# A change to a kernel

A Trainium2 kernel in raw Bass. Each change is traced through the code before it is run; then its result is given, and at the end why.

## The inputs

From the reference program:

~~~python
kernel_name = 'mk_audio_tower_d2_tok_aud1d256_r4_f2f723'
~~~

The reference program's inputs, by name, type and shape:

~~~text
x: float32 [16, 4096]
L0_attn_Wq: float32 [64, 256]
L0_attn_Wkv: float32 [64, 512]
L0_attn_Wout: float32 [256, 64]
L0_attn_bout: float32 [64]
L0_attn_Wg: float32 [64, 256]
L0_attn_bg: float32 [256]
L0_attn_lq1: float32 [16]
L0_attn_lk1: float32 [16]
L0_attn_lq2: float32 [16]
L0_attn_lk2: float32 [16]
L0_attn_ln_gamma: float32 [32]
L0_attn_ln_beta: float32 [32]
L0_ffn_Wr: float32 [64, 8]
L0_ffn_br: float32 [8]
L0_ffn_W1: float32 [8, 64, 128]
L0_ffn_b1: float32 [8, 128]
L0_ffn_W2: float32 [8, 128, 64]
L0_ffn_b2: float32 [8, 64]
L0_ffn_gamma: float32 [64]
L0_ffn_beta: float32 [64]
L1_attn_Wk: float32 [64, 64]
L1_attn_bk: float32 [64]
L1_attn_Wq: float32 [64, 64]
L1_attn_bq: float32 [64]
L1_attn_Wv: float32 [64, 64]
L1_attn_bv: float32 [64]
L1_attn_Wr: float32 [64, 64]
L1_attn_br: float32 [64]
L1_ffn_sW1: float32 [64, 64]
L1_ffn_sb1: float32 [64]
L1_ffn_sW2: float32 [64, 128]
L1_ffn_sb2: float32 [128]
L1_ffn_sW3: float32 [128, 64]
L1_ffn_sb3: float32 [64]
L1_ffn_eW1: float32 [4, 64, 128]
L1_ffn_eb1: float32 [4, 128]
L1_ffn_eW2: float32 [4, 128, 64]
L1_ffn_eb2: float32 [4, 64]
L1_ffn_eW3: float32 [4, 64, 64]
L1_ffn_eb3: float32 [4, 64]
L1_ffn_gW: float32 [64, 4]
L1_ffn_gb: float32 [4]
~~~

## The kernel

This version passes the check below. Parts that the changes do not touch are left out, as marked.

~~~python
import math
from contextlib import ExitStack
import numpy as np
import concourse.bass as bass
from concourse import mybir
F32 = mybir.dt.float32
BF16 = mybir.dt.bfloat16
ALU = mybir.AluOpType
ACT = mybir.ActivationFunctionType
AX = mybir.AxisListType
B = 16
L = 4096
# ... lines 13 to 25 left out
VH = 32
# ... lines 27 to 60 left out
    def link(self, instruction):
        self.step(instruction)
        self.wait()
def shape_constants():
# ... lines 65 to 97 left out
    average = np.kron(np.eye(128 // VH), np.full((VH, VH), 1.0 / VH)).astype(np.float32)
# ... lines 99 to 106 left out
def build_tower(nc, x, k64, wout, bout, bg, lq1, lk1, lq2, lk2, ln_gamma, ln_beta,
# ... lines 108 to 111 left out
    NQKVG = 4 * 256
    NW1 = NE * FH
    NM1 = D + ME * MH + ME
    NK64 = NQKVG + NW1 + NM1
    KQ = TILES // 4
    with ExitStack() as ctx:
# ... lines 118 to 140 left out
        WS = sb("WS", [128, 3, NK64], BF16)
        WF = sb("WF", [128, NK64])
# ... lines 143 to 151 left out
        consts_in = sem("consts_in"); ident_in = sem("ident_in"); windows_in = sem("windows_in"); weights_in = sem("weights_in")
# ... lines 153 to 170 left out
        q_taken = sem("q_taken"); k_taken = sem("k_taken"); q_second = sem("q_second"); k_second = sem("k_second"); v_copied = sem("v_copied")
        q_parts = sem("q_parts"); k_parts = sem("k_parts")
        q_written = sem("q_written"); k_written = sem("k_written")
        stacks_in = [sem("stacks_in_even"), sem("stacks_in_odd")]
        scores_done = sem("scores_done"); maxes_taken = sem("maxes_taken")
        max_parts = sem("max_parts"); max_turned = sem("max_turned"); max_copied = sem("max_copied")
        max_rows_in = [sem("max_rows_in_first"), sem("max_rows_in_second")]
        scoresT_done = sem("scoresT_done"); exps_ready = sem("exps_ready")
        quad_done = sem("quad_done"); inv_ready = sem("inv_ready"); quad_scaled = sem("quad_scaled")
        heads_out = sem("heads_out");
        squares_taken = sem("squares_taken"); var_done = sem("var_done"); hrstd_ready = sem("hrstd_ready")
        head_normed = sem("head_normed"); gated = sem("gated"); wout_done = sem("wout_done")
        h_updated = sem("h_updated"); act_chain2 = sem("act_chain2"); act_logs = sem("act_logs")
        max_chain = sem("max_chain"); ones_made = sem("ones_made"); late_weights = sem("late_weights")
        one = ExitStack()
        with one:
            def sa(name, shape, dt=F32):
                return one.enter_context(nc.sbuf_tensor(name, shape, dt))
            W = sa("W", [128, TILES, 32])
            SW = sa("SW", [128, KQ, TP])
            TX = sa("TX", [128, 2, KQ, TP])
            TP2 = sa("TP2", [128, 2, KQ, TP])
            TG = sa("TG", [128, 2, KQ, TP])
            SQ = sa("SQ", [128, TILES, D])
            MG = sa("MG", [128, TILES, BINS])
            MZ = sa("MZ", [128, TILES, BINS])
            ML = sa("ML", [128, TILES, BINS])
            XC = sa("XC", [128, TILES, D])
            XS = sa("XS", [128, TILES, 3 * D], BF16)
            WM8 = sa("WM8", [128, 8])
            values_centered = sem("values_centered"); weights_first = sem("weights_first")
            block = one.enter_context(nc.Block("front"))
            @block.sync
            def _(sp):
                sp.wait_ge(windows_zeroed, 1)
                def src(offset, n, width):
                    return bass.AP(tensor=x.tensor, offset=offset, ap=[[HOP, n], [L, B], [1, width]])
                tiles = W[:].rearrange("p (b j) s -> p j b s", j=2)
                for lo, hi in ((0, 112), (112, LAST)):
                    sp.dma_start(tiles[1 + lo:1 + hi, 0, :, 0:TAPS], src(HOP * (1 + lo) - 1, hi - lo, TAPS)).then_inc(windows_in, 16)
                    sp.dma_start(tiles[lo:hi, 1, :, 0:TAPS], src(HOP * (TP + lo) - 1, hi - lo, TAPS)).then_inc(windows_in, 16)
                sp.dma_start(tiles[0:1, 0, :, 1:TAPS], src(0, 1, TAPS - 1)).then_inc(windows_in, 16)
                sp.dma_start(tiles[0:1, 0, :, 0:1], src(0, 1, 1), allow_slow_non_contiguous=True).then_inc(windows_in, 16)
                for half in (0, 64):
                    sp.dma_start(WF[half:half + 64, :], k64).then_inc(weights_in, 16)
                sp.dma_start(WO[:], wout.rearrange("(g p) n -> p g n", g=2)).then_inc(small_in, 16)
                sp.dma_start(BO[:], bass.AP(tensor=bout.tensor, offset=0, ap=[[0, 128], [1, D]])).then_inc(small_in, 16)
                for n, v in enumerate((lq1, lk1, lq2, lk2)):
                    sp.dma_start(LV[:, n, :], bass.AP(tensor=v.tensor, offset=0, ap=[[0, 128], [1, DH]])).then_inc(small_in, 16)
            @block.scalar
            def _(act):
                nc.scalar.preload_act_table_set("natural_log_exp_and_others")
                act.dma_start(ident[:], c_ident).then_inc(ident_in, 16)
                act.dma_start(taps[:], c_taps).then_inc(consts_in, 16)
                act.dma_start(shift[:], c_shift).then_inc(consts_in, 16)
                act.dma_start(dft[:], c_dft).then_inc(consts_in, 16)
                act.dma_start(average[:], c_average).then_inc(consts_in, 16)
                act.dma_start(BG[:], bg.rearrange("(g p) -> p g", g=2), allow_slow_non_contiguous=True).then_inc(small_in, 16)
                for n, v in enumerate((ln_gamma, ln_beta)):
                    act.dma_start(GB[:, n:n + 1], bass.AP(tensor=v.tensor, offset=0, ap=[[0, 4], [1, VH], [1, 1]]), allow_slow_non_contiguous=True).then_inc(small_in, 16)
                chain = Chain(act, act_chain)
# ... lines 232 to 239 stand in the diff
                    part = (slice(None), u, slice(4 * n, 4 * n + 4), slice(None))
                    chain.step(nc.scalar.activation(TG[part], TX[part], ACT.Square, bias=bias[:, 0:1]))
# ... lines 242 to 247 stand in the diff
                nc.scalar.copy(WS[:, 0, NQKVG:NK64], WF[:, NQKVG:NK64]).then_inc(weights_first, 1)
                halves = [slice(0, B), slice(B, TILES)]
                for n in range(2):
                    act.wait_ge(power_ready, n + 1)
                    nc.scalar.activation(MG[:, halves[n], :], SQ[:, halves[n], 0:BINS], ACT.Sqrt).then_inc(magnitude_ready, 1)
                for n in range(2):
                    act.wait_ge(excess_ready, n + 1)
                    nc.scalar.activation(MZ[:, halves[n], :], MZ[:, halves[n], :], ACT.Sigmoid).then_inc(mask_ready, 1)
                nc.scalar.preload_act_table_set("natural_log_exp_and_others")
                for n in range(2):
                    part = (slice(None), halves[n], slice(None))
                    act.wait_ge(gap_ready, n + 1)
                    chain.link(nc.scalar.activation(ML[part], ML[part], ACT.Abs))
                    chain.link(nc.scalar.activation(ML[part], ML[part], ACT.Exp, scale=-1.0))
                    nc.scalar.activation(ML[part], ML[part], ACT.Ln, bias=bias[:, 3:4]).then_inc(log_ready, 1)
                act.wait_ge(lam_products, 2)
                nc.scalar.activation(LS[:, 2:4], LS[:, 0:2], ACT.Exp).then_inc(lam_exps, 1)
                for n in range(2):
                    part = (slice(None), halves[n], slice(None))
                    act.wait_ge(centered, n + 1)
                    nc.scalar.activation(SQ[part], XC[part], ACT.Square).then_inc(csq_ready, 1)
                for n in range(2):
                    act.wait_ge(var_ready, n + 1)
                    chain.link(nc.scalar.activation(st[:, 2, halves[n]], st[:, 1, halves[n]], ACT.Ln, scale=1.0 / D, bias=bias[:, 2:3]))
                    nc.scalar.activation(st[:, 3, halves[n]], st[:, 2, halves[n]], ACT.Exp, scale=-0.5).then_inc(rstd_ready, 1)
                for n in range(2):
                    act.wait_ge(normed, n + 1)
                    nc.scalar.copy(XS[:, halves[n], D:2 * D], XC[:, halves[n], :]).then_inc(x1_ready, 1)
                for n in range(2):
                    act.wait_ge(rest_ready, n + 1)
                    nc.scalar.copy(XS[:, halves[n], 0:D], XC[:, halves[n], :]).then_inc(x2_ready, 1)
                for k in range(4):
                    act.wait_ge(x_turned, k + 1)
                    nc.scalar.copy(XT[:, 0, 1024 * k:1024 * k + 1024], bank_bf16(k)).then_inc(xt0_copied, 1)
            @block.gpsimd
            def _(pool):
                nc.gpsimd.memset(W[:], 0.0).then_inc(windows_zeroed, 1)
                for n, value in enumerate((-0.7, 1.3, EPS, 1.0)):
                    m = nc.gpsimd.memset(bias[:, n:n + 1], value)
                m.then_inc(consts_made, 1)
                pool.wait_ge(ident_in, 16)
                nc.gpsimd.tensor_copy(identb[:], ident[:]).then_inc(consts_made, 1)
                chain = Chain(pool, pool_chain)
                pool.wait_ge(weights_first, 1)
                part = slice(0, NQKVG)
                chain.link(nc.gpsimd.tensor_tensor(WR[:, part], WF[:, part], WS[:, 0, part], ALU.subtract))
                chain.link(nc.gpsimd.tensor_copy(WS[:, 1, part], WR[:, part]))
                nc.gpsimd.tensor_tensor(WS[0:64, 2, part], WR[0:64, part], WS[0:64, 1, part], ALU.subtract).then_inc(weights_split, 1)
                pool.wait_ge(weights_split, 1)
                nc.gpsimd.tensor_copy(WS[64:128, 2, part], WS[64:128, 0, part]).then_inc(weights_split, 1)
                pool.wait_ge(weights_split, 2)
                pool.wait_ge(small_in, 16 * 9)
                chain.step(nc.gpsimd.tensor_scalar(GB[:, 2:4], GB[:, 0:2], 1.0 - LAMBDA_INIT, None, ALU.mult))
            @block.tensor
            def _(pe):
                pe.wait_ge(ident_in, 16); pe.wait_ge(consts_in, 64)
                pe.wait_ge(windows_in, 16 * 6)
                for q in range(KQ):
                    t = nc.tensor.transpose(PS[:, q // 4, 128 * (q % 4):128 * (q % 4) + 128], W[:, 4 * q:4 * q + 4, :], ident[:])
                    if q % 4 == 3:
                        t.then_inc(windows_turned, 1)
                for n in range(2):
                    pe.wait_ge(windows_copied, 2 if n else 1)
                    for u in range(2):
                        value, slope = ((2 + u, 4 + u), (6 + u, u))[n]
                        rhs = SW[:, 4 * n:4 * n + 4, :]
                        nc.tensor.matmul(PS[:, value, :], taps[:, u, :], rhs, start=True, stop=True)
                        nc.tensor.matmul(PS[:, slope, :], taps[:, 2 + u, :], rhs, start=True, stop=True).then_inc(interpolated, 1)
                for q in range(KQ):
                    for u in range(2):
                        pe.wait_ge(kernels_ready, 2 * (q // 4) + u + 1)
                        t = nc.tensor.matmul(PS[:, 2 + q // 2, 128 * (2 * (q % 2) + u):128 * (2 * (q % 2) + u) + 128],
                                             TX[:, u, q, :], dft[:], start=True, stop=True)
                    if q % 2:
                        t.then_inc(spectrum_done, 1)
                pe.wait_ge(consts_made, 2)
                for kind in range(2):
                    for k in range(4):
                        if k % 2 == 0:
                            pe.wait_ge((x2_ready, x_split)[kind], k // 2 + 1)
                        for t in range(8):
                            m = nc.tensor.transpose(bank_bf16(4 * kind + k)[:, 128 * t:128 * t + 128],
                                                    XS[:, 8 * k + t, D * kind:D * kind + 128], identb[:])
                        m.then_inc(x_turned, 1)
# ... lines 332 to 342 stand in the diff
                    value, slope = ((2 + u, 4 + u), (6 + u, u))[n]
                    part = (slice(None), u, slice(4 * n, 4 * n + 4), slice(None))
# ... lines 345 to 350 stand in the diff
                    nc.vector.tensor_tensor(TX[part], TP2[part], TG[part], ALU.add).then_inc(kernels_ready, 1)
                vec.wait_ge(small_in, 16 * 9)
                for n in range(2):
                    chain.link(nc.vector.tensor_tensor(LV[:, 2 * n, :], LV[:, 2 * n, :], LV[:, 2 * n + 1, :], ALU.mult))
                    nc.vector.tensor_reduce(LS[:, n:n + 1], LV[:, 2 * n, :], AX.X, ALU.add).then_inc(lam_products, 1)
                halves = [slice(0, B), slice(B, TILES)]
                for n in range(2):
                    vec.wait_ge(squares_ready, 2 * n + 2)
                    nc.vector.tensor_tensor(SQ[:, halves[n], 1:BINS - 1], SQ[:, halves[n], 1:BINS - 1], SQ[:, halves[n], BINS:D], ALU.add).then_inc(power_ready, 1)
                def peak(n):
                    return st[:, 0, halves[n]].unsqueeze(2).broadcast_to([128, B, BINS])
                for n in range(2):
                    vec.wait_ge(magnitude_ready, n + 1)
                    chain.link(nc.vector.tensor_reduce(st[:, 0, halves[n]], MG[:, halves[n], :], AX.X, ALU.max))
                    nc.vector.scalar_tensor_tensor(out=MZ[:, halves[n], :], in0=peak(n), scalar=-0.12, in1=MG[:, halves[n], :], op0=ALU.mult, op1=ALU.add).then_inc(excess_ready, 1)
                for n in range(2):
                    part = (slice(None), halves[n], slice(None))
                    vec.wait_ge(mask_ready, n + 1)
                    chain.link(nc.vector.tensor_tensor(MG[part], MG[part], MZ[part], ALU.mult))
                    nc.vector.scalar_tensor_tensor(out=ML[part], in0=peak(n), scalar=-0.9, in1=MG[part], op0=ALU.mult, op1=ALU.add).then_inc(gap_ready, 1)
                    chain.step(nc.vector.scalar_tensor_tensor(out=MZ[part], in0=peak(n), scalar=0.9, in1=MG[part], op0=ALU.mult, op1=ALU.min))
                chain.wait()
                for n in range(2):
                    vec.wait_ge(log_ready, n + 1)
                    chain.step(nc.vector.tensor_tensor(H[:, halves[n], 0:BINS], MZ[:, halves[n], :], ML[:, halves[n], :], ALU.subtract))
                    chain.link(nc.vector.tensor_tensor(H[:, halves[n], BINS:D], MZ[:, halves[n], BINS - 2:0:-1], ML[:, halves[n], BINS - 2:0:-1], ALU.subtract))
                    chain.link(nc.vector.tensor_reduce(st[:, 0, halves[n]], H[:, halves[n], :], AX.X, ALU.add))
                    nc.vector.scalar_tensor_tensor(out=XC[:, halves[n], :], in0=st[:, 0, halves[n]].unsqueeze(2).broadcast_to([128, B, D]), scalar=-1.0 / D,
                                                   in1=H[:, halves[n], :], op0=ALU.mult, op1=ALU.add).then_inc(centered, 1)
                for n in range(2):
                    vec.wait_ge(csq_ready, n + 1)
                    nc.vector.tensor_reduce(st[:, 1, halves[n]], SQ[:, halves[n], :], AX.X, ALU.add).then_inc(var_ready, 1)
                for n in range(2):
                    vec.wait_ge(rstd_ready, n + 1)
                    nc.vector.tensor_tensor(XC[:, halves[n], :], XC[:, halves[n], :], st[:, 3, halves[n]].unsqueeze(2).broadcast_to([128, B, D]), ALU.mult).then_inc(normed, 1)
                for n in range(2):
                    part = (slice(None), halves[n], slice(None))
                    vec.wait_ge(x1_ready, n + 1)
                    nc.vector.tensor_tensor(XC[part], XC[part], XS[:, halves[n], D:2 * D], ALU.subtract).then_inc(rest_ready, 1)
                for n in range(2):
                    part = (slice(None), halves[n], slice(None))
                    vec.wait_ge(x2_ready, n + 1)
                    nc.vector.tensor_tensor(XS[:, halves[n], 2 * D:3 * D], XC[part], XS[:, halves[n], 0:D], ALU.subtract).then_inc(x_split, 1)
                vec.wait_ge(lam_exps, 1)
                chain.link(nc.vector.tensor_tensor(LS[:, 4:5], LS[:, 3:4], LS[:, 2:3], ALU.subtract))
                chain.link(nc.vector.tensor_scalar(LS[:, 5:6], LS[:, 4:5], -LAMBDA_INIT, None, ALU.add))
                for k in range(4):
                    vec.wait_ge(x_turned, 4 + k + 1)
                    nc.vector.tensor_copy(XT[:, 1, 1024 * k:1024 * k + 1024], bank_bf16(4 + k)).then_inc(xt1_copied, 1)
        with ExitStack() as two:
            def sa(name, shape, dt=F32):
                return two.enter_context(nc.sbuf_tensor(name, shape, dt))
            QP = [sa(f"QP{p}", [128, 2, 3, 2, NTP], BF16) for p in range(2)]
            QR = sa("QR", [128, 2, 2, NTP])
            QS = [sa(f"QS{p}", [STACK + MAXROWS, SH, NTP], BF16) for p in range(2)]
            KS = [sa(f"KS{p}", [STACK + MAXROWS, SH, NTP], BF16) for p in range(2)]
            NM = sa("NM", [128, SH, 2])
            NP = sa("NP", [128, 2, 2, 3, SH // 2], BF16)
            NR = sa("NR", [128, 2, SH // 2])
            MT = [sa(f"MT{g}", [3 * SH // 2, 2, TP], BF16) for g in range(2)]
            EX = [sa(f"EX{p}", [128, 4, 2, NTP]) for p in range(2)]
            V = [sa(f"V{p}", [128, 2, 8 * VH]) for p in range(2)]
            ones = sa("ones", [128, VH])
# ... lines 414 to 429 left out
            class Signal:
                def __init__(self, i, c):
                    self.n = i * 2 + c if not isinstance(i, int) or i else c
                    self.p = c % 2
                    self.pair = i + c // 2 if not isinstance(i, int) or i or c >= 2 else 0
                    self.i, self.c = i, c
                def next(self, k):
                    return Signal(self.i, self.c + k)
# ... lines 438 to 440 left out
            def upto(value, most=B):
                return min(value, most) if isinstance(value, int) else value
            def schedule(eng, prologue, step, epilogue):
                prologue()
                step(Signal(0, 0), True, True, False)
                step(Signal(0, 1), True, True, True)
                with eng.Fori(0, B // 2 - 2) as i:
                    step(Signal(i, 2), True, True, True)
                    step(Signal(i, 3), True, True, True)
                step(Signal(0, B - 2), False, True, True)
                step(Signal(0, B - 1), False, False, True)
                epilogue()
            def left(eng, ops, t, which, taken, ready):
                eng.wait_ge(taken, t.n + 1)
                ops.tensor_tensor(QR[:, which], QR[:, which], QP[t.p][:, which, 0], ALU.subtract).then_inc(ready, 1)
            def third(eng, ops, t, which, second, ready):
                eng.wait_ge(second, t.n + 1)
                ops.tensor_tensor(QP[t.p][:, which, 2], QR[:, which], QP[t.p][:, which, 1], ALU.subtract).then_inc(ready, 1)
            def split(eng, ops, t):
                left(eng, ops, t, 0, q_taken, q_left)
                left(eng, ops, t, 1, k_taken, k_left)
                third(eng, ops, t, 0, q_second, q_parts)
                third(eng, ops, t, 1, k_second, k_parts)
            def split_keys_first(eng, ops, t):
                left(eng, ops, t, 1, k_taken, k_left)
                left(eng, ops, t, 0, q_taken, q_left)
                third(eng, ops, t, 1, k_second, k_parts)
                third(eng, ops, t, 0, q_second, q_parts)
            block = two.enter_context(nc.Block("attention"))
            @block.sync
            def _(sp):
                part = 2 * DH * 8 * NTP
                rows = 8 * NTP
                def park(t):
                    q_sc, k_sc = scratch[t.p, 0], scratch[t.p, 1]
                    for h in range(2):
                        wait_apart(sp, stack_in[t.p][h], t.pair * 96, sp_passed)
                    def queries():
                        sp.wait_ge(q_parts, t.n + 1)
                        sp.dma_start(q_sc.rearrange("s g d h t -> (d h) (s g) t"), QP[t.p][:, 0].rearrange("p s g t -> p (s g) t")).then_inc(q_written, 16)
                    def keys():
                        sp.wait_ge(k_parts, t.n + 1)
                        sp.dma_start(k_sc.rearrange("s g d h t -> (d h) (s g) t"), QP[t.p][:, 1].rearrange("p s g t -> p (s g) t")).then_inc(k_written, 16)
                    if isinstance(t.n, int) and t.n < 2:
                        queries()
                        keys()
                    else:
                        keys()
                        queries()
                def stack(t, g):
                    wait_apart(sp, q_written, (t.n + 1) * 16, sp_passed)
                    wait_apart(sp, k_written, (t.n + 1) * 16, sp_passed)
                    wait_apart(sp, scoresT_done, (t.n - 2) * 16 + 8 * (g + 1), sp_passed)
                    heads = slice(8 * g, 8 * g + 8)
                    q0, k0 = scratch[t.p, 0, 0, g].offset, scratch[t.p, 1, 0, g].offset
                    for dst, base, first, reps, pstep, at in ((QS, q0, 0, 3, 0, 0), (QS, q0, 1, 2, 0, 3), (QS, q0, 2, 1, 0, 5),
                                                              (KS, k0, 0, 3, part, 0), (KS, k0, 0, 2, part, 3), (KS, k0, 0, 1, part, 5)):
                        src = bass.AP(tensor=scratch.tensor, offset=base + first * part, ap=[[rows, DH], [pstep, reps], [1, rows]])
                        sp.dma_start(dst[t.p][DH * at:DH * (at + reps), heads, :], src).then_inc(stack_in[t.p][g], 16)
                def max_rows(t, g):
# ... lines 501 to 511 stand in the diff
                        park(b.next(2))
                        stack(b.next(2), 0)
                    if nxt:
                        max_rows(b.next(1), 0)
                    if front:
                        stack(b.next(2), 1)
                schedule(sp, prologue, step, lambda: None)
            @block.tensor
            def _(pe):
                def project_q(t):
                    after(pe, max_copied, t.n * 2 - 2)
                    after(pe, q_taken, t.n)
                    for m in range(2):
                        for s in range(3):
                            mm = nc.tensor.matmul(PS[:, 7, NTP * m:NTP * m + NTP], WS[:, s, 128 * m:128 * m + 128],
                                                  XT[:, s // 2, bass.ds(t.n * NTP, NTP)], start=(s == 0), stop=(s == 2))
                    mm.then_inc(q_done, 1)
                def project_k(t):
                    after(pe, h_updated, t.n - 3)
                    after(pe, k_taken, t.n)
                    for m in range(2):
                        for s in range(3):
                            mm = nc.tensor.matmul(PS[:, 6, NTP * m:NTP * m + NTP], WS[:, s, 256 + 128 * m:384 + 128 * m],
                                                  XT[:, s // 2, bass.ds(t.n * NTP, NTP)], start=(s == 0), stop=(s == 2))
                    mm.then_inc(k_done, 1)
                def project_v(t):
                    pe.wait_ge(q_taken, upto(t.n + 2))
                    after(pe, max_copied, t.n * 2)
                    for j in range(2):
                        for s in range(3):
                            mm = nc.tensor.matmul(PS[:, 7, 256 * j:256 * j + 256], XT[:, s // 2, bass.ds(t.n * NTP + TP * j, TP)],
                                                  WS[:, s, 512:768], start=(s == 0), stop=(s == 2))
                    mm.then_inc(v_done, 1)
                def turn_maxes(t, g):
                    if g == 0:
                        pe.wait_ge(v_copied, t.n + 1)
                    else:
                        pe.wait_ge(max_copied, t.n * 2 + 1)
                    wait_apart(pe, max_parts, t.n * 2 + (g + 1), pe_passed)
                    for j in range(2):
                        tr = nc.tensor.transpose(bank_bf16(7)[0:3 * HALF, TP * j:TP * j + TP], NP[:, g, j].rearrange("p s h -> p (s h)"), identb[:])
                    tr.then_inc(max_turned, 1)
                def head_variance(t):
                    pe.wait_ge(k_taken, upto(t.n + 4))
                    after(pe, h_updated, t.n)
                    pe.wait_ge(squares_taken, t.n + 1)
                    for g in range(2):
                        mm = nc.tensor.matmul(PS[:, 6, NTP * g:NTP * g + NTP], average[:], OQ[:, g, :], start=True, stop=True)
                    mm.then_inc(var_done, 1)
                def project_out(t):
                    pe.wait_ge(hrstd_ready, t.n + 1)
                    pe.wait_ge(gated, t.n + 1)
                    for j in range(2):
                        for g in range(2):
                            mm = nc.tensor.matmul(PS[:, 6, D * j:D * j + D], U[:, g, TP * j:TP * j + TP], WO[:, g, :], start=(g == 0), stop=(g == 1))
                    mm.then_inc(wout_done, 1)
                def scores(t, s):
                    if s % 8 == 0:
                        pe.wait_ge(stack_in[t.p][s // 8], t.pair * 96 + 96)
                    after(pe, maxes_taken, t.n * 16 + (s - 1))
# ... lines 572 to 581 left out
                def values(t, q, piece):
# ... lines 583 to 589 left out
                    for c in range(4):
                        head = 4 * (q // 2) + c
                        w = V[t.p][0:rows, j, VH * head:VH * head + VH] if half == 0 else ones[0:rows, :]
# ... lines 593 to 595 left out
                def prologue():
                    for c in range(2):
                        project_q(Signal(0, c))
                        project_k(Signal(0, c))
                    for n in range(GATES):
                        if n >= GATES_AHEAD:
                            for s in range(2 * (n - GATES_AHEAD), 2 * (n - GATES_AHEAD) + 2):
                                scores(Signal(0, 0), s)
                        after(pe, gates_used, n + 1 - GATE_BANKS)
                        half, part, bank = gate_place(n)
                        for s in range(3):
                            mm = nc.tensor.matmul(bank, WS[:, s, 768 + 128 * half:896 + 128 * half], XT[:, s // 2, part], start=(s == 0), stop=(s == 2))
                        mm.then_inc(gates_done, 1)
                        if n == GATES_AHEAD + 3:
                            project_v(Signal(0, 0))
                        if n == GATES_AHEAD + 4:
                            pe.wait_ge(ones_made, 3)
                            turn_maxes(Signal(0, 0), 0)
                    for s in range(2 * (GATES - GATES_AHEAD), SH):
                        scores(Signal(0, 0), s)
# ... lines 616 to 641 left out
                def epilogue():
                    last = Signal(0, B - 1)
# ... lines 644 to 649 left out
            def _(act):
# ... lines 651 to 695 left out
                def prologue():
                    for c in range(2):
                        q_take(Signal(0, c))
                        k_take(Signal(0, c))
                        second(Signal(0, c), 0, q_left, q_second)
                        second(Signal(0, c), 1, k_left, k_second)
                    for n in range(GATES):
# ... lines 703 to 705 left out
                        if n == GATES_AHEAD + 3:
                            v_copy(Signal(0, 0))
                        if n == GATES_AHEAD + 4:
                            max_copy(Signal(0, 0), 0)
# ... lines 710 to 739 left out
                def epilogue():
                    last = Signal(0, B - 1)
# ... lines 742 to 747 left out
            def _(vec):
# ... lines 749 to 760 left out
                def take_max(t, s):
                    vec.wait_ge(scores_done, t.n * 16 + (s + 1))
                    nc.vector.tensor_reduce(NM[:, s, :], PS[:, s % 2, :].rearrange("p (j k) -> p j k", j=2)[:, :, 0:NT], AX.X, ALU.max, negate=True).then_inc(maxes_taken, 1)
# ... lines 764 to 788 left out
                def prologue():
                    split(vec, nc.vector, Signal(0, 0))
                    split(vec, nc.vector, Signal(0, 1))
                    for g in range(2):
                        for s in range(HALF * g, HALF * g + HALF):
                            take_max(Signal(0, 0), s)
                        split_max(Signal(0, 0), g)
# ... lines 796 to 815 left out
                def epilogue():
                    last = Signal(0, B - 1)
# ... lines 818 to 823 left out
            def _(pool):
# ... lines 825 to 828 left out
                def add_bout():
                    for n in range(4):
                        h = H[:, 8 * n:8 * n + 8, :]
                        nc.gpsimd.tensor_tensor(h, h, BO[:].unsqueeze(1).broadcast_to([128, 8, D]), ALU.add).then_inc(bout_added, 1)
                def split_later_weights(pieces):
                    width = (NK64 - NQKVG) // 4
                    for n in pieces:
                        last = Chain(pool, late_weights, 4 * n)
                        part = slice(NQKVG + width * n, NQKVG + width * n + width)
                        last.link(nc.gpsimd.tensor_tensor(WR[:, part], WF[:, part], WS[:, 0, part], ALU.subtract))
                        last.link(nc.gpsimd.tensor_copy(WS[:, 1, part], WR[:, part]))
                        last.link(nc.gpsimd.tensor_tensor(WS[0:64, 2, part], WR[0:64, part], WS[0:64, 1, part], ALU.subtract))
                        last.link(nc.gpsimd.tensor_copy(WS[64:128, 2, part], WS[64:128, 0, part]))
# ... lines 842 to 857 left out
                schedule(pool, prologue, step, lambda: join(Signal(0, B - 1), 1))
# ... lines 859 to 878 left out
        def across(column, width):
            return column.unsqueeze(2).broadcast_to([128, QT, width])
        class Norm:
# ... lines 882 to 886 left out
            def vector(self, before=None):
                src, dst = self.src, self.dst
                chain = Chain(nc.vector, self.chain)
                for n in range(QUARTERS):
                    if before is not None:
                        before(n)
                    chain.link(nc.vector.tensor_reduce(st[:, 0, quarter(n)], src[:, quarter(n), :], AX.X, ALU.add))
                    nc.vector.scalar_tensor_tensor(out=dst[:, quarter(n), :], in0=across(st[:, 0, quarter(n)], D), scalar=-1.0 / D,
                                                   in1=src[:, quarter(n), :], op0=ALU.mult, op1=ALU.add).then_inc(self.centered, 1)
                for n in range(QUARTERS):
                    nc.vector.wait_ge(self.squared, n + 1)
                    nc.vector.tensor_reduce(st[:, 1, quarter(n)], SQ2[:, quarter(n), :], AX.X, ALU.add).then_inc(self.summed, 1)
# ... lines 899 to 901 left out
            def vector_center(self, n):
                src, dst = self.src, self.dst
                chain = Chain(nc.vector, self.chain, n)
                chain.link(nc.vector.tensor_reduce(st[:, 0, quarter(n)], src[:, quarter(n), :], AX.X, ALU.add))
                nc.vector.scalar_tensor_tensor(out=dst[:, quarter(n), :], in0=across(st[:, 0, quarter(n)], D), scalar=-1.0 / D,
                                               in1=src[:, quarter(n), :], op0=ALU.mult, op1=ALU.add).then_inc(self.centered, 1)
            def vector_sum(self, n):
                nc.vector.wait_ge(self.squared, n + 1)
                nc.vector.tensor_reduce(st[:, 1, quarter(n)], SQ2[:, quarter(n), :], AX.X, ALU.add).then_inc(self.summed, 1)
# ... lines 911 to 931 left out
        class Turn:
# ... lines 933 to 949 left out
            def scalar_first(self, normed, n):
                nc.scalar.wait_ge(normed, n + 1)
                nc.scalar.copy(XS2[:, quarter(n), D:2 * D], self.src[:, quarter(n), :]).then_inc(self.first, 1)
            def scalar_second(self, n):
                nc.scalar.wait_ge(self.left, n + 1)
                nc.scalar.copy(XS2[:, quarter(n), 0:D], self.rest[:, quarter(n), :]).then_inc(self.second, 1)
# ... lines 956 to 960 left out
            def scalar_copies(self, quarters=range(QUARTERS), bank=None):
                for n in quarters:
                    nc.scalar.wait_ge(self.turned[0], n + 1)
                    nc.scalar.copy(XT[:, 0, 1024 * n:1024 * n + 1024], bank_bf16(n if bank is None else bank)).then_inc(self.copied0, 1)
# ... lines 965 to 993 left out
        with nc.Block("routing") as blk:
# ... lines 995 to 1054 left out
            def _(vec):
# ... lines 1056 to 1063 left out
                c.link(v.tensor_reduce(RC[:, 0:1], R[:, 0, :], AX.X, ALU.max))
                v.tensor_scalar(R[:, 1, :], R[:, 0, :], RC[:, 0:1], None, ALU.subtract).then_inc(logits_shifted, 1)
                vec.wait_ge(weights_exp, 1)
                c.link(v.tensor_reduce(RC[:, 1:2], R[:, 2, :], AX.X, ALU.add))
# ... lines 1068 to 1074 left out
                c.link(v.tensor_reduce(RC[:, 4:5], R[:, 9, :], AX.X, ALU.max))
# ... lines 1076 to 1078 left out
                c.link(v.tensor_reduce(RC[:, 5:6], R[:, 5, :], AX.X, ALU.add))
# ... lines 1080 to 1082 left out
                others = w.unsqueeze(1).broadcast_to([B, NE, NE])
                own = w.unsqueeze(2).broadcast_to([B, NE, NE])
# ... lines 1085 to 1089 left out
                c.link(v.tensor_reduce(R[:, 14, :], RQ[:, 0], AX.X, ALU.add))
                c.step(v.tensor_scalar(R[:, 10, :], R[:, 14, :], 0.0, None, ALU.is_equal))
                c.link(v.tensor_scalar(R[:, 11, :], R[:, 14, :], 1.0, None, ALU.is_equal))
                for s in range(2):
                    c.link(v.tensor_tensor(R[:, 15, :], R[:, 10 + s, :], w, ALU.mult))
                    c.link(v.tensor_reduce(RC[:, 6 + s:7 + s], R[:, 15, :], AX.X, ALU.add))
# ... lines 1096 to 1105 left out
                for s in range(2):
                    c.step(v.tensor_scalar(R4[:, :, s], diag, RC[:, 10 + s:11 + s], None, ALU.mult))
                    c.link(v.tensor_tensor(R[:, 15, :], R[:, 10 + s, :], numbers, ALU.mult))
                    c.link(v.tensor_reduce(RC[:, 12:13], R[:, 15, :], AX.X, ALU.add))
# ... lines 1110 to 1116 left out
                v.tensor_tensor(BE[:], B2[:].unsqueeze(1).broadcast_to([NE, B, D]), OT[:, 2, :].unsqueeze(2).broadcast_to([NE, B, D]), ALU.mult).then_inc(one_hots_copied, 1)
# ... lines 1118 to 1130 left out
        with ExitStack() as three:
# ... lines 1132 to 1149 left out
            def pick(eng, copy, passed, s, n, w):
# ... lines 1151 to 1153 left out
                copy(P1[:, w, s], WS[:, :, bass.ds(e * FH + NQKVG, FH)]).then_inc(picked[s], 1)
                copy(P2[:, w, s, :], W2[:, bass.ds(e, 1), :].rearrange("p e d -> p (e d)")).then_inc(picked[s], 1)
            beta_added = sem("beta_added")
            with nc.Block("ffn") as blk:
                @blk.gpsimd
                def _(pool):
                    for n in range(QUARTERS):
                        h = H[:, quarter(n), :]
                        nc.gpsimd.tensor_tensor(h, h, GA[:, 1, :].unsqueeze(1).broadcast_to([128, QT, D]), ALU.add).then_inc(beta_added, 1)
# ... lines 1163 to 1186 left out
                def _(act):
# ... lines 1188 to 1193 left out
                    def step(n, c):
                        gelu(n + 1, (c + 1) % 2)
                        if c < B - PICKS + 1:
                            pick(act, nc.scalar.copy, act_passed, 1, n + PICKS - 1, (c + PICKS - 1) % PICKS)
                    for n in range(PICKS - 1):
                        pick(act, nc.scalar.copy, act_passed, 1, n, n)
# ... lines 1200 to 1224 left out
        M1 = NQKVG + NW1
# ... lines 1226 to 1231 left out
        with ExitStack() as four:
# ... lines 1233 to 1288 left out
            with nc.Block("linear_attention_and_experts") as blk:
# ... lines 1290 to 1389 left out
                def _(pe):
# ... lines 1391 to 1437 left out
                    def logits(q):
                        pe.wait_ge(mturn.copied0, q + 1)
                        pe.wait_ge(mturn.copied1, q + 1)
                        for t in range(QT * q, QT * q + QT):
                            for s in range(3):
                                mm = nc.tensor.matmul(PS[:, 7, ME * t:ME * t + ME], XT[:, s // 2, TP * t:TP * t + TP], WS[:, s, GATE:GATE + ME], start=(s == 0), stop=(s == 2))
# ... lines 1444 to 1446 left out
                    def first(n):
                        for g in range(GROUPS):
# ... lines 1449 to 1453 left out
                            for s in range(3):
                                mm = nc.tensor.matmul(place(g), WS[:, s, column:column + 128], XT[:, s // 2, bass.ds(n * NTP, NTP)], start=(s == 0), stop=(s == 2))
# ... lines 1456 to 1532 left out
                def _(act):
# ... lines 1534 to 1545 left out
                    def copy_turned(n):
                        act.wait_ge(qf_turned, n + 1)
                        after(act, context_done, n)
                        nc.scalar.copy(KT[:, 0, :], PS[:, 3, 0:128])
                        nc.scalar.copy(KT[0:LAST, 1, :], PS[0:LAST, 3, 128:256]).then_inc(kt_copied, 1)
                        after(act, agg_done, n)
                        nc.scalar.copy(QF[:], PS[:, 3, NTP:2 * NTP]).then_inc(qf_copied, 1)
                    def copy_attended(n):
                        act.wait_ge(agg_done, n + 1)
                        after(act, proj_done, n)
                        nc.scalar.copy(AG[:], PS[:, 6, 0:NTP]).then_inc(agg_copied, 1)
# ... lines 1557 to 1649 left out
                def _(vec):
                    onorm.vector()
                    def add_ffn(n):
                        xr = XR[:, quarter(n), :]
                        vec.wait_ge(onorm.done, n + 1)
                        nc.vector.tensor_tensor(xr, xr, GA[:, 0, :].unsqueeze(1).broadcast_to([128, QT, D]), ALU.mult).then_inc(gamma_times, 1)
# ... lines 1656 to 1662 left out
                    def queries(n):
# ... lines 1664 to 1666 left out
                        qchain.link(nc.vector.tensor_tensor(QB[:], half, AR[:, 0, :].unsqueeze(1).broadcast_to([128, 2, 128]), ALU.add))
                        groups = QB[:].rearrange("p j (g k) -> p (j g) k", k=LK)
                        qchain.link(nc.vector.tensor_reduce(QM[:, 0, :], groups, AX.X, ALU.max))
                        nc.vector.tensor_tensor(groups, groups, QM[:, 0, :].unsqueeze(2).broadcast_to([128, 32, LK]), ALU.subtract).then_inc(qshift_ready, 1)
                    def divide_queries(n):
                        vec.wait_ge(qexp_ready, n + 1)
                        egroups = QE[n % 2][:].rearrange("p j (g k) -> p (j g) k", k=LK)
                        qchain.link(nc.vector.tensor_reduce(QM[:, 1, :], egroups, AX.X, ALU.add))
                        qchain.link(nc.vector.reciprocal(QM[:, 2, :], QM[:, 1, :]))
                        nc.vector.tensor_tensor(egroups, egroups, QM[:, 2, :].unsqueeze(2).broadcast_to([128, 32, LK]), ALU.mult).then_inc(qsoft_ready, 1)
                    def keys(n):
# ... lines 1678 to 1680 left out
                        ychain.link(nc.vector.tensor_reduce(KM[:, 0:1], PS[:, 0, NTP * p:NTP * p + NT], AX.X, ALU.max))
                        ychain.link(nc.vector.tensor_tensor(KM[:, 0:1], KM[:, 0:1], AB[:, 0:1], ALU.add))
                        nc.vector.tensor_tensor(KM[:, 4 + p:5 + p], AB[:, 0:1], KM[:, 0:1], ALU.subtract).then_inc(kmax_ready, 1)
                    def values(n):
# ... lines 1685 to 1687 left out
                        nc.vector.tensor_tensor(VT[n % 2][:], half, AR[:, 1, :].unsqueeze(1).broadcast_to([128, 2, 128]), ALU.add).then_inc(vt_ready, 1)
# ... lines 1689 to 1702 left out
                    def take_logits(q):
# ... lines 1704 to 1706 left out
                        v.tensor_tensor(ZL[:, tiles], z, GBB[:].unsqueeze(1).broadcast_to([128, QT, ME]), ALU.add).then_inc(logits_taken, 1)
                    def gates_first(q0, q1):
# ... lines 1709 to 1711 left out
                        c.link(v.tensor_reduce(GS[:, 0, tiles], ZL[:, tiles], AX.X, ALU.max))
                        v.tensor_tensor(ZL[:, tiles], ZL[:, tiles], GS[:, 0, tiles].unsqueeze(2).broadcast_to([128, nt, ME]), ALU.subtract).then_inc(gates_shifted, 1)
                    def gates_ranks(q0, q1, turn):
# ... lines 1715 to 1718 left out
                        c.link(v.tensor_reduce(GS[:, 0, tiles], g1, AX.X, ALU.add))
                        c.link(v.reciprocal(GS[:, 1, tiles], GS[:, 0, tiles]))
                        c.link(v.tensor_tensor(g1, g1, GS[:, 1, tiles].unsqueeze(2).broadcast_to([128, nt, ME]), ALU.mult))
                        others = g1.unsqueeze(2).broadcast_to([128, nt, ME, ME])
                        own = g1.unsqueeze(3).broadcast_to([128, nt, ME, ME])
                        earlier = RT[:, EARLIER4:EARLIER4 + ME * ME].rearrange("p (e j) -> p e j", e=ME).unsqueeze(1).broadcast_to([128, nt, ME, ME])
# ... lines 1725 to 1729 left out
                        c.link(v.tensor_reduce(g2, qa, AX.X, ALU.add))
                        for s in range(2):
                            c.link(v.scalar_tensor_tensor(out=GQ[:, 0, tiles, 0, :], in0=g2, scalar=float(s), in1=g1, op0=ALU.is_equal, op1=ALU.mult))
                            c.link(v.tensor_reduce(GS[:, 1 + s, tiles], GQ[:, 0, tiles, 0, :], AX.X, ALU.add))
                        v.tensor_tensor(GS[:, 3, tiles], GS[:, 2, tiles], GS[:, 1, tiles], ALU.subtract).then_inc(gates_gap, 1)
                    def gates_weights(q0, q1, turn):
# ... lines 1736 to 1742 left out
                        for s in range(2):
                            c.link(v.scalar_tensor_tensor(out=GQ[:, s, tiles, 0, :], in0=g2, scalar=float(s), in1=GS[:, 1 + s, tiles].unsqueeze(2).broadcast_to([128, nt, ME]), op0=ALU.is_equal, op1=ALU.mult))
                        c.link(v.tensor_tensor(G5[:, tiles, 0:ME], GQ[:, 0, tiles, 0, :], GQ[:, 1, tiles, 0, :], ALU.add))
                    def combine(n):
# ... lines 1747 to 1749 left out
                        nc.vector.tensor_tensor(WM[:], y, G5[:, bass.ds(n * 2, 2), :].unsqueeze(3).broadcast_to([128, 2, GROUPS, D]), ALU.mult).then_inc(weighted, 1)
                        vec.wait_ge(weighted, n + 1)
                        nc.vector.tensor_reduce(MO[:], WM[:].rearrange("p j e f -> p j f e"), AX.X, ALU.add).then_inc(sum_chain, 1)
# ... lines 1753 to 1834 left out
    for to, name in (("wout", "Wout"), ("bout", "bout"), ("bg", "bg"), ("lq1", "lq1"), ("lk1", "lk1"), ("lq2", "lq2"),
                     ("lk2", "lk2"), ("ln_gamma", "ln_gamma"), ("ln_beta", "ln_beta")):
# ... lines 1837 to 1849 left out
~~~

## The check

Each version is built for the chip and then run in the instruction-level simulator with its race detector on. The run must end, and the outputs must be finite and agree with the reference within bounds. A version can fail by a data race, a semaphore race, a deadlock, NaN or inf, wrong values, a read of memory that it has not written, or a refusal by the build. The simulator fills memory that was never written with NaN and refuses most reads of bytes that still belong to an earlier tile. The race detector takes semaphore waits and drains, with what follows from them, as order. Queue order serves between TensorE's matmuls and transposes, except in the row-tile case below; on another engine it does not order a compute instruction's write after an earlier compute instruction's read, whatever the distance. It also counts as data races, when nothing orders them, two engines on one PSUM bank and 32-partition quadrant, reads included; two matmuls from different row tiles of one tiling mode into one bank and quadrant; and two Pool instructions in which different Q7 cores both read or both write the same 16 partitions, the cores being counted from each operand's start partition. A wait on an engine's compute instruction covers its earlier compute instructions. Most reads of SBUF or PSUM bytes last written under another tensor's name are refused, padding included.

## Change 1, to the kernel above

~~~diff
--- before.py
+++ after.py
@@ -232,8 +232,6 @@
                 for k in range(2):
                     act.wait_ge(windows_turned, k + 1)
                     nc.scalar.copy(SW[:, 4 * k:4 * k + 4, :], PS[:, k, :].rearrange("p (q t) -> p q t", q=4)).then_inc(windows_copied, 1)
-                act.wait_ge(values_centered, 1)
-                nc.scalar.copy(WS[:, 0, 0:NQKVG], WF[:, 0:NQKVG]).then_inc(weights_first, 1)
                 act.wait_ge(consts_made, 1)
                 for s, (n, u) in enumerate(((0, 0), (0, 1), (1, 0), (1, 1))):
                     act.wait_ge(points_ready, s + 1)
@@ -242,6 +240,9 @@
                     chain.step(nc.scalar.activation(TP2[part], TX[part], ACT.Square, bias=bias[:, 1:2]))
                     chain.wait()
                     nc.scalar.activation(TG[part], TG[part], ACT.Exp, scale=-0.5).then_inc(terms_ready, 1)
+                    if s == 1:
+                        act.wait_ge(values_centered, 1)
+                        nc.scalar.copy(WS[:, 0, 0:NQKVG], WF[:, 0:NQKVG]).then_inc(weights_first, 1)
                 for k in range(4):
                     act.wait_ge(spectrum_done, k + 1)
                     nc.scalar.activation(SQ[:, 8 * k:8 * k + 8, :], PS[:, 2 + k, :].rearrange("p (t f) -> p t f", t=8), ACT.Square).then_inc(squares_ready, 1)
@@ -332,11 +333,6 @@
             @block.vector
             def _(vec):
                 chain = Chain(vec, vec_chain)
-                vec.wait_ge(weights_in, 32)
-                heads = WF[:, 2 * 256:3 * 256].rearrange("p (h v) -> p h v", v=VH)
-                chain.link(nc.vector.tensor_reduce(WM8[:], heads, AX.X, ALU.add))
-                nc.vector.scalar_tensor_tensor(out=heads, in0=WM8[:].unsqueeze(2).broadcast_to([128, 8, VH]), scalar=-1.0 / VH,
-                                               in1=heads, op0=ALU.mult, op1=ALU.add).then_inc(values_centered, 1)
                 vec.wait_ge(consts_in, 64)
                 sh = shift[:].unsqueeze(1).broadcast_to([128, 4, TP])
                 for s, (n, u) in enumerate(((0, 0), (0, 1), (1, 0), (1, 1))):
@@ -345,6 +341,12 @@
                     vec.wait_ge(interpolated, s + 1)
                     chain.link(nc.vector.tensor_tensor(TP2[part], PS[:, slope, :].rearrange("p (q t) -> p q t", q=4), sh, ALU.mult))
                     nc.vector.tensor_tensor(TX[part], PS[:, value, :].rearrange("p (q t) -> p q t", q=4), TP2[part], ALU.add).then_inc(points_ready, 1)
+                    if s == 1:
+                        vec.wait_ge(weights_in, 32)
+                        heads = WF[:, 2 * 256:3 * 256].rearrange("p (h v) -> p h v", v=VH)
+                        chain.link(nc.vector.tensor_reduce(WM8[:], heads, AX.X, ALU.add))
+                        nc.vector.scalar_tensor_tensor(out=heads, in0=WM8[:].unsqueeze(2).broadcast_to([128, 8, VH]), scalar=-1.0 / VH,
+                                                       in1=heads, op0=ALU.mult, op1=ALU.add).then_inc(values_centered, 1)
                 for s, (n, u) in enumerate(((0, 0), (0, 1), (1, 0), (1, 1))):
                     part = (slice(None), u, slice(4 * n, 4 * n + 4), slice(None))
                     vec.wait_ge(terms_ready, s + 1)
@@ -501,11 +503,13 @@
                     sp.wait_ge(max_copied, t.n * 2 + (g + 1))
                     sp.dma_start(QS[t.p][STACK:STACK + MAXROWS, HALF * g:HALF * g + HALF, :], MT[g][:].rearrange("h j t -> h (j t)")).then_inc(max_rows_in[g], 16)
                 def prologue():
-                    for c in range(2):
-                        park(Signal(0, c))
-                        for g in range(2):
-                            stack(Signal(0, c), g)
+                    park(Signal(0, 0))
+                    park(Signal(0, 1))
+                    stack(Signal(0, 0), 0)
+                    stack(Signal(0, 0), 1)
+                    stack(Signal(0, 1), 0)
                     max_rows(Signal(0, 0), 0)
+                    stack(Signal(0, 1), 1)
                 def step(b, front, nxt, tail):
                     max_rows(b, 1)
                     if front:
~~~

### Trace

1. The hunks in diff order.
   - Act, removal: the wait `values_centered, 1` and the copy WF to `WS[:, 0, 0:NQKVG]` with `weights_first` +1 leave their place before the kernel-point loop.
   - Act, insertion: the same two lines stand after the `terms_ready` increment of s == 1.
   - Vector, removal: the wait `weights_in, 32`, the reduce into WM8 and the in-place centering of `WF[:, 512:768]` leave the front of the block.
   - Vector, insertion: the same lines stand after the `points_ready` increment of s == 1.
   - Sync, attention prologue: formerly park(0), stack(0,0), stack(0,1), park(1), stack(1,0), stack(1,1), max_rows(0,0). Now park(0), park(1), stack(0,0), stack(0,1), stack(1,0), max_rows(0,0), stack(1,1). It touches scratch, QP, QS, KS, MT, `q_written`, `k_written`, `stack_in`, `max_rows_in[0]`.

2. Act move. Does Act now wait on something that waits on Act? At s = 0 Act needs `points_ready` 1, at s = 1 it needs 2, then `values_centered` 1. Vector gives `points_ready` 2 after `interpolated` 2, which PE raises in its n = 0 pass after `windows_copied` 1, raised earlier by Act. Vector then needs only `weights_in` 32, from the two sync DMAs for half = 0 and 64. No edge returns to Act's later work, so there is no cycle here.

3. Readers of `weights_first`. Pool runs `pool.wait_ge(weights_first, 1)` and then reads `WF[:, 0:1024]` and `WS[:, 0, 0:1024]`. The increments are still two, both on Act: the moved copy first, then `nc.scalar.copy(WS[:, 0, NQKVG:NK64], ...)` after the loop. ScalarE is a strict FIFO by the Trainium skill's PSUM page, so value 1 comes from the moved copy. Pool's later work is delayed but keeps its order.

4. Who covers the WF bytes? The moved Act copy follows `values_centered` 1, which follows Vector's wait on `weights_in` 32, the full count of both DMAs. The later Act read of `WF[:, NQKVG:]` is also behind that wait. Nothing reads WF between the old and new places: Act's s = 0 and s = 1 work uses TX, TG, TP2 and bias.

5. Vector move. WM8 is written by the reduce and read by `scalar_tensor_tensor`; `chain.link` puts a wait between them. Output and in1 are the same heads view, WF[:, 512:768], element for element. The neighbours before it write TX and TP2, the next loop reads TP2 and TG; none touches WF. The names `heads`, `s` and `part` do not disturb later code, since the second loop reassigns `part`. Chain order changes, but each link waits for its own count and the total is the same. SBUF operands are fp32 as before.

6. Could PE stall because Vector is late with s = 2? PE's n = 1 matmuls need `windows_copied` 2 from Act, issued before the Act loop. Act's terms of s = 2 need `points_ready` 3, and Vector reaches that after centering. Closed, only timing moves.

7. Sync prologue, park. park(0): `q_parts` 1, then the DMA from QP[0][:, 0] to `scratch[0, 0]` with `q_written` +16; then `k_parts` 1 and the DMA with `k_written` +16. The waits on `stack_in` use pair 0, value 0. park(1) now follows: `q_parts` 2, DMA from QP[1] to `scratch[1, 0]` with +16 on the same `q_written`; `k_parts` 2 likewise on `k_written`. The scratch halves and QP tiles are distinct, so the two parks have no byte conflict.

8. Then stack(0, 0) waits `q_written >= (0 + 1) * 16 = 16` and `k_written >= 16`. Can only park(0) meet that? Two DMAs are now behind `q_written`, 32 in all. Before the change, stack(0, 0) passed `q_written` 16 before park(1) was issued, so the 16 could come from park(0) alone. Now nothing on sync waits for `q_written` 16 before park(1)'s `dma_start`.

9. Is there an order from another engine? park(1) depends on `q_parts` 2, raised by Vector's `third` for Signal(0, 1). Its inputs are `q_taken` 2 and `q_second` 2. The printed Vector prologue has `split(vec, nc.vector, Signal(0, 0))` then `split(..., Signal(0, 1))` with only take and second signals as waits. Act's prologue is q_take, k_take, second, second for c = 0 and 1; the bodies are left out. Signal(0, 1) uses QP[1], so its reuse needs no completed park(0), which reads QP[0]. No printed line makes `q_parts` 2 imply that park(0) landed.

10. Does the shared sync queue order them? The Trainium skill's DMA page states that completion is not FIFO per issuing engine, and warns that with two DMAs in flight on one semaphore a wait for the first count can pass before the first has fully landed, since early engine completions of the second fill it. So 8 increments from park(0) and 8 from park(1) satisfy 16. Then stack(0, 0) reads `scratch[0, 0]` while part of it is still being written. `k_written` has the same shape.

11. Later trips. stack(1, 0) waits 32, the sum of both, which is safe. In the loop, step does park(b+2) and stack(b+2, 0) with wait (n+1)*16; at n = 2 that is 48, with 32 already passed, so one park is in flight. n = 15 gives 256 in the same way. The fault sits only in the prologue at n = 0.

12. max_rows(0, 0) before stack(1, 1). It waits `max_copied` 1. Act raises it after PE's `turn_maxes(Signal(0, 0), 0)`, which follows scores of Signal(0, 0) only. Those need `stack_in[0][0]` at 96, and for s >= 8 `stack_in[0][1]`, both already issued. No prologue work of PE shown needs stack(1, 1). The max rows land at `QS[0][STACK:...]`, while stack(1, 1) writes QS[1] and KS[1]. Each stack's six DMAs add 96 to their own `stack_in` entry and are awaited only in full. No cycle and no overlap appear.

13. Weighing. The front-block moves hold on every link. The prologue makes two unawaited DMAs share `q_written` and `k_written`, and the first wait at 16 can be met by either one's increments. The scratch read-before-landed race follows from that same wait and comes behind it. The forecast is a semaphore race at stack(0, 0); a left-out Act line that made `q_taken` or `q_second` wait for park(0) is the only way out.

Verdict before the run: it fails with a semaphore race (chance of passing: 6 in 100).

### Result

The version failed with a semaphore race.

~~~text
SemaphoreRace: SP (I-439) waits for semaphore $154 q_written >= 16, which can be met by SP (I-431) (incremented it to 16) and also by SP (I-435) (incremented it to 32): on hardware the wait may pass after either.
~~~

## Trying a fix

Steps 8 to 10 found this: SP (I-431) is likely the query DMA of park(0) and SP (I-435) that of park(1). The repair makes both of park(0)'s written counts precede park(1), because `k_written` has the same slip; two waits between the parks do so.

~~~diff
--- before.py
+++ after.py
@@ -505,4 +505,6 @@
                 def prologue():
                     park(Signal(0, 0))
+                    sp.wait_ge(q_written, 16)
+                    sp.wait_ge(k_written, 16)
                     park(Signal(0, 1))
                     stack(Signal(0, 0), 0)
~~~

Park(1)'s increments now come after the increments from park(0) that the waits at 16 count, so only park(0) can meet them. Both new waits need only DMAs already issued, so they close no cycle, and no total changes. Park(1) still precedes stack(0, 0), and the other moves stay. The remaining risk is a fault hidden behind this one, in the moved front work or in max_rows(0, 0) before stack(1, 1); step 12 found none there. Chance of passing: 93 in 100.

The patched version passed the check.

The run shows that neither the wait on `q_written` nor the one on `k_written` is refused any longer, though the patched version was not run on a chip. The message named only `q_written`; that `k_written` needed its own wait follows from the printed code, since no run had one wait without the other. The patch gives up the overlap of the two parks' transfers. The wait on `k_written` also holds the second park's query DMA, which shares no semaphore with the first key DMA; it could stand just before the second key DMA. A written semaphore for each parity would keep the overlap. The moved hunks passed only together.

## Why change 1 failed

The Trainium skill's DMA page gives the deciding rule: two DMAs in flight on one semaphore can fill a count between them, and completion is not FIFO per issuing engine. A chip would be harmed too (not run): the stack could copy queries from `scratch` before they had all landed. Before the change, the waits inside the first stack stood ahead of the second park and kept the two apart.

The trace in hindsight. The forecast was right, and by the true cause; steps 8 and 10 decide the case, and both hold. Step 9 rested partly on left-out bodies: Act's `q_take`, `k_take` and `second` are not printed, and they might have ordered `park(Signal(0, 1))` after the first landing. The message settles that doubt for `q_written`. Steps 2 to 6 on the front block and step 12 on `max_rows(Signal(0, 0), 0)` agree with the patched version, which keeps the front-block moves and still issues that max-row DMA before `stack(Signal(0, 1), 1)`.

To carry over. When DMA producers that share one counting semaphore are hoisted ahead of a consumer, add up every increment that can be in flight at the consumer's wait: the wait value must need all of them, or the earlier transfer must have been awaited before the later one is issued.
